# A change to a kernel

A Trainium2 kernel in Tile. Each change is traced through the code before it is run; then its result is given, and at the end why.

## The inputs

From the reference program:

~~~python
kernel_name = 'mk_perceiver_d1_seqx_r2_31ae89'
~~~

The reference program's inputs, by name, type and shape:

~~~text
x: float32 [16, 128, 512]
ctx_1024: float32 [16, 2048, 512]
L0_attn_Wq_down: float32 [512, 1024]
L0_attn_Wk_down: float32 [512, 1024]
L0_attn_Wv_down: float32 [512, 1024]
L0_attn_Wq_up_c: float32 [64, 16]
L0_attn_Wq_up_e: float32 [64, 16]
L0_attn_Wk_up_c: float32 [64, 16]
L0_attn_Wk_up_e: float32 [64, 16]
L0_attn_Wv_up: float32 [64, 32]
L0_attn_Wc: float32 [512, 512]
L0_ffn_Wr: float32 [8, 512]
L0_ffn_A: float32 [8, 64, 512]
L0_ffn_Bw: float32 [8, 512, 64]
~~~

## The kernel

This version passes the check below.

~~~python
import math
from contextlib import ExitStack
import numpy as np
import concourse.bass as bass
import concourse.tile as tile
from concourse import bacc, mybir
from concourse._compat import with_exitstack
from concourse.bass_utils import run_bass_kernel_spmd
F32 = mybir.dt.float32
AF = mybir.ActivationFunctionType
ALU = mybir.AluOpType
AX = mybir.AxisListType
PSUM = bass.MemoryType.PSUM
P = 128
B, S, V, D = 16, 128, 2048, 512
H, L, DH = 16, 64, 32
DE = DH // 2
E, R = 8, 64
KC = D // P
VC = V // 512
HC = H // 4
GB = 2
EPS = 1e-5
SCALE = 1.0 / math.sqrt(DH)
NEG = -1e30
C_ID, C_MASK, C_COS, C_SIN, C_BLK, C_RANK = 0, 128, 256, 272, 288, 292
C_N = 300
def constants():
    c = np.zeros((P, C_N), np.float32)
    c[:, C_ID : C_ID + P] = np.eye(P)
    c[:, C_MASK : C_MASK + P] = np.where(np.tril(np.ones((S, S), bool)), 0.0, NEG)
    inv = (1.0 / np.float32(10000.0) ** (np.arange(0, DE, 2, dtype=np.float32) / DE)).astype(np.float32)
    freqs = np.arange(S, dtype=np.float32)[:, None] * inv[None, :]
    emb = np.concatenate((freqs, freqs), axis=-1)
    c[:, C_COS : C_COS + DE] = np.cos(emb)
    c[:, C_SIN : C_SIN + DE] = np.sin(emb) * np.tile(np.array([-1.0, 1.0], np.float32), DE // 2)
    c[:, C_BLK : C_BLK + 4] = np.arange(P)[:, None] // 32 == np.arange(4)[None, :]
    c[:, C_RANK : C_RANK + E] = np.arange(E, 0, -1)
    return c
@with_exitstack
def perceiver_block(ctx: ExitStack, tc: tile.TileContext, io: dict, out: bass.AP):
    nc = tc.nc
    const = ctx.enter_context(tc.tile_pool(name="const", bufs=1))
    p1 = ctx.enter_context(tc.tile_pool(name="p1", bufs=1))
    p2 = ctx.enter_context(tc.tile_pool(name="p2", bufs=2))
    p3 = ctx.enter_context(tc.tile_pool(name="p3", bufs=3))
    p4 = ctx.enter_context(tc.tile_pool(name="p4", bufs=4))
    p6 = ctx.enter_context(tc.tile_pool(name="p6", bufs=6))
    ps_tr = ctx.enter_context(tc.tile_pool(name="ps_tr", bufs=3, space=PSUM))
    ps_sc = ctx.enter_context(tc.tile_pool(name="ps_sc", bufs=2, space=PSUM))
    ps_acc = ctx.enter_context(tc.tile_pool(name="ps_acc", bufs=3, space=PSUM))
    cst = const.tile([P, C_N], F32, name="cst")
    nc.sync.dma_start(cst, io["consts"])
    ident = cst[:, C_ID : C_ID + P]
    mhalf = const.tile([P, 1], F32, name="mhalf")
    nc.gpsimd.memset(mhalf, -0.5)
    def bank(pool, tag, name):
        return pool.tile([P, 512], F32, tag=tag, name=name)
    def layernorm(src, name):
        stats = p2.tile([P, 6], F32, tag="stats", name=f"st_{name}")
        nc.vector.bn_stats(stats, src)
        mv = p2.tile([P, 2], F32, tag="mv", name=f"mv_{name}")
        nc.vector.bn_aggr(mv, stats)
        rstd = p2.tile([P, 1], F32, tag="rstd", name=f"rs_{name}")
        nc.gpsimd.tensor_scalar_add(rstd, mv[:, 1:2], EPS)
        nc.gpsimd.tensor_tensor(rstd, rstd, mhalf, ALU.pow)
        h = p2.tile([P, D], F32, tag="h", name=f"h_{name}")
        nc.vector.tensor_scalar(h, src, mv[:, 0:1], rstd, ALU.subtract, ALU.mult)
        return h
    def transposed(src, dst, name):
        tr = bank(ps_tr, "tr", f"tr_{name}")
        for c in range(4):
            nc.tensor.transpose(tr[:, c * P : (c + 1) * P], src[:, c * P : (c + 1) * P], ident)
        nc.scalar.copy(dst, tr.rearrange("p (c t) -> p c t", c=4))
    w = {}
    def load_weights():
        for n in ("q", "k", "v"):
            w[n] = const.tile([P, KC, D], F32, name=f"w_{n}")
        w["c"] = const.tile([P, KC, D], F32, name="w_c")
        w["a"] = const.tile([P, KC, E * R], F32, name="w_a")
        w["b"] = const.tile([P, KC, D], F32, name="w_b")
        w["r"] = const.tile([P, KC, E], F32, name="w_r")
        for n in ("q", "k", "v"):
            up = const.tile([P, 2 * DH], F32, name=f"up_{n}")
            nc.vector.memset(up, 0.0)
            for j in range(2):
                rows, at = slice(j * L, (j + 1) * L), j * DH
                if n == "v":
                    nc.gpsimd.dma_start(up[rows, at : at + DH], io["Wv_up"])
                else:
                    nc.gpsimd.dma_start(up[rows, at : at + DE], io[f"W{n}_up_c"])
                    nc.gpsimd.dma_start(up[rows, at + DE : at + DH], io[f"W{n}_up_e"])
            down = []
            for g in range(2):
                pool, tag = ((p1, "att"), (p2, "sc"))[g] if n == "k" else (p6, "ctx")
                t = pool.tile([P, 4, D], F32, tag=tag, name=f"down_{n}_{g}")
                nc.gpsimd.dma_start(
                    t, io[f"W{n}_downT"][g * 512 : (g + 1) * 512].rearrange("(a p) c -> p a c", p=P)
                )
                down.append(t)
            for c in range(KC):
                ps = bank(ps_acc, "acc", f"fold_{n}_{c}")
                for pair in range(H // 2):
                    nc.tensor.matmul(
                        ps[:, pair * 2 * DH : (pair + 1) * 2 * DH],
                        down[pair // 4][:, pair % 4, c * P : (c + 1) * P],
                        up,
                        start=True,
                        stop=True,
                    )
                if c % 2:
                    nc.vector.tensor_copy(w[n][:, c, :], ps)
                else:
                    nc.scalar.copy(w[n][:, c, :], ps)
        nc.gpsimd.dma_start(w["c"], io["Wc"].rearrange("(c p) n -> p c n", p=P))
        nc.gpsimd.dma_start(w["a"], io["AT"].rearrange("(c p) n -> p c n", p=P))
        nc.gpsimd.dma_start(w["b"], io["BT"].rearrange("(c p) n -> p c n", p=P))
        nc.gpsimd.dma_start(w["r"], io["WrT"].rearrange("(c p) n -> p c n", p=P))
    state = {}
    group = {}
    waiting = []
    def front(b):
        x = p2.tile([P, D], F32, tag="x", name=f"x_{b}")
        nc.sync.dma_start(x, io["x"][b])
        cts = []
        for v in range(VC):
            ct = p6.tile([P, 4, D], F32, tag="ctx", name=f"ctx_{b}_{v}")
            nc.sync.dma_start(
                ct, io["ctx"][b, v * 512 : (v + 1) * 512].rearrange("(p j) d -> p j d", j=4)
            )
            cts.append(ct)
        h = layernorm(x, f"1_{b}")
        hT = p2.tile([P, KC, S], F32, tag="hT1", name=f"hT1_{b}")
        transposed(h, hT, f"1_{b}")
        yield
        sc = p2.tile([P, V], F32, tag="sc", name=f"sc_{b}")
        mx = p2.tile([P, VC], F32, tag="mx", name=f"mx_{b}")
        def turn(v, c):
            tr = bank(ps_tr, "tr", f"trc_{b}_{v}_{c}")
            for j in range(4):
                nc.tensor.transpose(
                    tr[:, j * P : (j + 1) * P], cts[v][:, j, c * P : (c + 1) * P], ident
                )
            t = p6.tile([P, 512], F32, tag="ctxT", name=f"ctxT_{b}_{v}_{c}")
            if c == 3:
                nc.vector.tensor_copy(t, tr)
            else:
                nc.scalar.copy(t, tr)
            return t
        order = [(v, c) for v in range(VC) for c in range(KC)]
        ahead = turn(*order[0])
        for i, (v, c) in enumerate(order):
            now = ahead
            if i + 1 < len(order):
                ahead = turn(*order[i + 1])
            if c == 0:
                ps = bank(ps_sc, "sc", f"psc_{b}_{v}")
            nc.tensor.matmul(ps, hT[:, c, :], now, start=(c == 0), stop=(c == KC - 1))
            if c == KC - 1:
                nc.vector.tensor_scalar(
                    sc[:, v * 512 : (v + 1) * 512], ps, 1.0, None, ALU.mult, ALU.max,
                    accum_out=mx[:, v : v + 1],
                )
            if c % 2:
                yield
        nm = p2.tile([P, 1], F32, tag="nm", name=f"nm_{b}")
        nc.vector.tensor_reduce(nm, mx, AX.X, ALU.max, negate=True)
        den = p2.tile([P, 1], F32, tag="den", name=f"den_{b}")
        nc.scalar.activation(sc, sc, AF.Exp, bias=nm, accum_out=den)
        rden = p2.tile([P, 1], F32, tag="rden", name=f"rden_{b}")
        nc.vector.reciprocal(rden, den)
        state[b] = (x, cts, sc, rden)
        yield
    def back(b):
        x, cts, sc, rden = state.pop(b)
        def turn(src, at, name):
            tr = bank(ps_tr, "tr", f"trp_{name}")
            for j in range(4):
                nc.tensor.transpose(
                    tr[:, j * P : (j + 1) * P], src[:, at + j * P : at + (j + 1) * P], ident
                )
            t = p3.tile([P, 4, P], F32, tag="pT", name=f"pT_{name}")
            nc.scalar.copy(t, tr.rearrange("p (j t) -> p j t", j=4))
            return t
        acc = bank(ps_acc, "acc", f"av_{b}")
        ahead = turn(sc, 0, f"{b}_0")
        for v in range(VC):
            now = ahead
            if v + 1 < VC:
                ahead = turn(sc, (v + 1) * 512, f"{b}_{v + 1}")
            for j in range(4):
                nc.tensor.matmul(
                    acc, now[:, j, :], cts[v][:, j, :],
                    start=(v == 0 and j == 0), stop=(v == VC - 1 and j == 3),
                )
            yield
        x1 = p2.tile([P, D], F32, tag="x1", name=f"x1_{b}")
        nc.vector.scalar_tensor_tensor(x1, acc, rden, x, ALU.mult, ALU.add)
        h = layernorm(x1, f"2_{b}")
        hT = p1.tile([P, KC, S], F32, tag="hT2", name=f"hT2_{b}")
        yield
        transposed(h, hT, f"2_{b}")
        qk = p1.tile([P, 2, D], F32, tag="qk", name=f"qk_{b}")
        vv = p1.tile([P, D], F32, tag="vv", name=f"vv_{b}")
        for i, n in enumerate(("q", "k", "v")):
            ps = bank(ps_acc, "acc", f"{n}_{b}")
            for c in range(KC):
                nc.tensor.matmul(ps, hT[:, c, :], w[n][:, c, :], start=(c == 0), stop=(c == KC - 1))
            nc.scalar.copy(vv if n == "v" else qk[:, i, :], ps)
            yield
        e = qk.rearrange("p i (h f) -> p (i h) f", f=DH)[:, :, DE:]
        turned = p1.tile([P, 2 * H, DE], F32, tag="turned", name=f"turned_{b}")
        for odd in range(2):
            nc.gpsimd.tensor_tensor(
                turned[:, :, odd::2],
                e[:, :, 1 - odd :: 2],
                cst[:, None, C_SIN + odd : C_SIN + DE : 2].to_broadcast([P, 2 * H, DE // 2]),
                ALU.mult,
            )
        nc.vector.tensor_tensor(
            e, e, cst[:, None, C_COS : C_COS + DE].to_broadcast([P, 2 * H, DE]), ALU.mult
        )
        nc.vector.tensor_tensor(e, e, turned, ALU.add)
        yield
        qT = p1.tile([P, HC, S], F32, tag="qT", name=f"qT_{b}")
        transposed(qk[:, 0, :], qT, f"q_{b}")
        trk = bank(ps_tr, "tr", f"trk_{b}")
        for c in range(HC):
            nc.tensor.transpose(trk[:, c * P : (c + 1) * P], qk[:, 1, c * P : (c + 1) * P], ident)
        yield
        att = p1.tile([P, H, S], F32, tag="att", name=f"att_{b}")
        for c in range(HC):
            kb = p2.tile([P, 4, S], F32, tag="kb", name=f"kb_{b}_{c}")
            nc.vector.tensor_tensor(
                kb,
                trk[:, None, c * P : (c + 1) * P].to_broadcast([P, 4, S]),
                cst[:, C_BLK : C_BLK + 4, None].to_broadcast([P, 4, S]),
                ALU.mult,
            )
            ps = bank(ps_sc, "sc", f"pss_{b}_{c}")
            nc.tensor.matmul(ps, qT[:, c, :], kb.rearrange("p h t -> p (h t)"), start=True, stop=True)
            nc.vector.tensor_tensor(
                att[:, 4 * c : 4 * c + 4, :],
                ps.rearrange("p (h t) -> p h t", h=4),
                cst[:, None, C_MASK : C_MASK + S].to_broadcast([P, 4, S]),
                ALU.add,
            )
            if c % 2:
                yield
        nmx = p2.tile([P, H], F32, tag="nmx", name=f"nmx_{b}")
        nc.vector.tensor_reduce(nmx, att, AX.X, ALU.max)
        nc.vector.tensor_scalar_mul(nmx, nmx, -SCALE)
        sm = p2.tile([P, H], F32, tag="sm", name=f"sm_{b}")
        rsm = p2.tile([P, H], F32, tag="rsm", name=f"rsm_{b}")
        for c in range(HC):
            for i in range(4 * c, 4 * c + 4):
                nc.scalar.activation(
                    att[:, i, :], att[:, i, :], AF.Exp,
                    bias=nmx[:, i : i + 1], scale=SCALE, accum_out=sm[:, i : i + 1],
                )
            hs = slice(4 * c, 4 * c + 4)
            nc.vector.reciprocal(rsm[:, hs], sm[:, hs])
            nc.vector.tensor_tensor(
                att[:, hs, :], att[:, hs, :], rsm[:, hs, None].to_broadcast([P, 4, S]), ALU.mult
            )
        yield
        flat = att.rearrange("p h t -> p (h t)")
        acc = bank(ps_acc, "acc", f"y_{b}")
        ahead = turn(flat, 0, f"a_{b}_0")
        for c in range(HC):
            now = ahead
            if c + 1 < HC:
                ahead = turn(flat, (c + 1) * 512, f"a_{b}_{c + 1}")
            for j in range(4):
                at = c * P + j * DH
                nc.tensor.matmul(
                    acc[j * DH : (j + 1) * DH, c * P : (c + 1) * P],
                    vv[:, at : at + DH], now[:, j, :], start=True, stop=True,
                )
            if c % 2:
                yield
        yT = p1.tile([P, HC, S], F32, tag="yT", name=f"yT_{b}")
        nc.scalar.copy(yT, acc.rearrange("p (c t) -> p c t", c=HC))
        acc = bank(ps_acc, "acc", f"o_{b}")
        for c in range(HC):
            nc.tensor.matmul(acc, yT[:, c, :], w["c"][:, c, :], start=(c == 0), stop=(c == HC - 1))
        x2 = p1.tile([P, D], F32, tag="x2", name=f"x2_{b}")
        nc.vector.tensor_tensor(x2, acc, x1, ALU.add)
        h = layernorm(x2, f"3_{b}")
        res = p4.tile([P, D], F32, tag="res", name=f"res_{b}")
        nc.gpsimd.tensor_tensor(res, x2, h, ALU.add)
        yield
        g = b % GB
        if g == 0:
            group["hT"] = p2.tile([P, KC, GB, S], F32, tag="hT3", name=f"hT3_{b}")
            group["res"] = []
        transposed(h, group["hT"][:, :, g, :], f"3_{b}")
        group["res"].append(res)
        yield
    def experts_in(b0):
        hT = group.pop("hT")
        lg = bank(ps_tr, "tr", f"lg_{b0}")
        for c in range(KC):
            nc.tensor.matmul(
                lg[:GB, :E], hT[:, c, :, 0], w["r"][:, c, :], start=(c == 0), stop=(c == KC - 1)
            )
        def small(n, tag):
            return p2.tile([GB, n], F32, tag=f"g_{tag}", name=f"g_{tag}_{b0}")
        rank = cst[:GB, C_RANK : C_RANK + E]
        z = small(E, "z")
        nc.vector.tensor_copy(z, lg[:GB, :E])
        top, first = [], []
        for n in range(2):
            m, key, k, one = small(1, f"m{n}"), small(E, f"key{n}"), small(1, f"k{n}"), small(E, f"one{n}")
            nc.vector.tensor_reduce(m, z, AX.X, ALU.max)
            nc.vector.scalar_tensor_tensor(key, z, m, rank, ALU.is_equal, ALU.mult)
            nc.vector.tensor_reduce(k, key, AX.X, ALU.max)
            nc.vector.tensor_scalar(one, rank, k, None, ALU.is_equal)
            top.append(m)
            first.append(one)
            if n == 0:
                rest = small(E, "rest")
                nc.vector.scalar_tensor_tensor(rest, one, -3e38, z, ALU.mult, ALU.add)
                z = rest
        nm, ex, dn = small(1, "nm"), small(1, "ex"), small(1, "dn")
        nc.vector.tensor_scalar_mul(nm, top[0], -1.0)
        nc.scalar.activation(ex, top[1], AF.Exp, bias=nm)
        nc.vector.tensor_scalar_add(dn, ex, 1.0)
        nc.vector.reciprocal(dn, dn)
        gate = small(E, "gate")
        nc.vector.scalar_tensor_tensor(gate, first[1], ex, first[0], ALU.mult, ALU.add)
        wide = p1.tile([GB, E, R], F32, tag="wide", name=f"wide_{b0}")
        nc.vector.tensor_scalar(
            wide, gate[:, :, None].to_broadcast([GB, E, R]), dn, None, ALU.mult
        )
        inner = []
        for half in range(2):
            ps = bank(ps_acc, "acc", f"mid_{b0}_{half}")
            for i in range(2):
                m = 2 * half + i
                for c in range(KC):
                    nc.tensor.matmul(
                        ps[:, i * GB * S : (i + 1) * GB * S],
                        w["a"][:, c, m * P : (m + 1) * P],
                        hT[:, c, :, :].rearrange("p g t -> p (g t)"),
                        start=(c == 0),
                        stop=(c == KC - 1),
                    )
            inner.append(ps)
        gp = bank(ps_tr, "tr", f"gp_{b0}")
        for m in range(KC):
            nc.tensor.matmul(
                gp[:, m * GB : (m + 1) * GB],
                wide.rearrange("b e r -> b (e r)")[:, m * P : (m + 1) * P],
                ident[:GB, :GB],
                start=True,
                stop=True,
            )
        gT = p2.tile([P, KC * GB], F32, tag="gT", name=f"gT_{b0}")
        nc.vector.tensor_copy(gT, gp[:, : KC * GB])
        mid = p1.tile([P, KC * GB, S], F32, tag="mid", name=f"mid_{b0}")
        for half, ps in enumerate(inner):
            at = slice(half * 2 * GB, (half + 1) * 2 * GB)
            nc.vector.tensor_tensor(
                mid[:, at, :],
                ps.rearrange("p (n t) -> p n t", t=S),
                gT[:, at, None].to_broadcast([P, 2 * GB, S]),
                ALU.mult,
            )
        waiting.append((b0, mid, group.pop("res")))
    def experts_out():
        b0, mid, res = waiting.pop()
        for g in range(GB):
            ps = bank(ps_acc, "acc", f"ffn_{b0}_{g}")
            for m in range(KC):
                nc.tensor.matmul(
                    ps, mid[:, m * GB + g, :], w["b"][:, m, :], start=(m == 0), stop=(m == KC - 1)
                )
            o = p2.tile([P, D], F32, tag="o", name=f"out_{b0}_{g}")
            nc.vector.tensor_tensor(o, ps, res[g], ALU.add)
            nc.gpsimd.dma_start(out[b0 + g], o)
    fill = (0, 0, 0, 1, 1, 0, 0, 0, 1, 1, 0, 1, 2, 0, 1, 1, 1)
    for _ in front(0):
        pass
    load_weights()
    for b in range(B):
        ahead = front(b + 1) if b + 1 < B else iter(())
        for i, _ in enumerate(back(b)):
            for _ in range(fill[i]):
                next(ahead, None)
        for _ in ahead:
            pass
        if b % GB == GB - 1:
            experts_in(b - GB + 1)
        elif waiting:
            experts_out()
    experts_out()
def kernel(**inputs):
    def laid(a):
        return np.ascontiguousarray(a)
    p = {k.removeprefix("L0_attn_").removeprefix("L0_ffn_"): np.asarray(v) for k, v in inputs.items()}
    arrays = {
        "x": laid(p["x"]),
        "ctx": laid(p["ctx_1024"]),
        "Wq_downT": laid(p["Wq_down"].T),
        "Wk_downT": laid(p["Wk_down"].T),
        "Wv_downT": laid(p["Wv_down"].T),
        "Wq_up_c": laid(p["Wq_up_c"]),
        "Wq_up_e": laid(p["Wq_up_e"]),
        "Wk_up_c": laid(p["Wk_up_c"]),
        "Wk_up_e": laid(p["Wk_up_e"]),
        "Wv_up": laid(p["Wv_up"]),
        "Wc": laid(p["Wc"]),
        "WrT": laid(p["Wr"].T),
        "AT": laid(p["A"].reshape(E * R, D).T),
        "BT": laid(p["Bw"].transpose(0, 2, 1).reshape(E * R, D)),
        "consts": constants(),
    }
    nc = bacc.Bacc("TRN2", target_bir_lowering=False, num_devices=1)
    io = {
        n: nc.dram_tensor(f"in_{n}_dram", a.shape, F32, kind="ExternalInput").ap()
        for n, a in arrays.items()
    }
    out = nc.dram_tensor("out_0_dram", (B, S, D), F32, kind="ExternalOutput").ap()
    with tile.TileContext(nc) as tc:
        perceiver_block(tc, io, out)
    r = run_bass_kernel_spmd(nc, [{f"in_{n}_dram": a for n, a in arrays.items()}], core_ids=[0])
    return r.results[0]["out_0_dram"]
~~~

## The check

Each version is built for the chip and then run in the instruction-level simulator with its race detector on. The run must end, and the outputs must be finite and agree with the reference within bounds. A version can fail by a data race, a semaphore race, a deadlock, NaN or inf, wrong values, a read of memory that it has not written, or a refusal by the build. The simulator fills memory that was never written with NaN and refuses most reads of bytes that still belong to an earlier tile. Tile gives a tile its slot at its first write; tiles of one tag take their slots in the order in which the code first writes them, while other ready work may be reordered; a deadlock over slots is found when the kernel is built.

## Change 1, to the kernel above

~~~diff
--- before.py
+++ after.py
@@ -7,10 +7,12 @@
 from concourse._compat import with_exitstack
 from concourse.bass_utils import run_bass_kernel_spmd
 F32 = mybir.dt.float32
+F32R = mybir.dt.float32r
 AF = mybir.ActivationFunctionType
 ALU = mybir.AluOpType
 AX = mybir.AxisListType
 PSUM = bass.MemoryType.PSUM
+DRAM = bass.MemoryType.DRAM
 P = 128
 B, S, V, D = 16, 128, 2048, 512
 H, L, DH = 16, 64, 32
@@ -19,12 +21,15 @@
 KC = D // P
 VC = V // 512
 HC = H // 4
-GB = 2
+GB = 4
 EPS = 1e-5
 SCALE = 1.0 / math.sqrt(DH)
 NEG = -1e30
-C_ID, C_MASK, C_COS, C_SIN, C_BLK, C_RANK = 0, 128, 256, 272, 288, 292
-C_N = 300
+C_ID, C_MASK, C_COS, C_SIN, C_RANK = 0, 128, 256, 272, 288
+C_N = 296
+POOL_T = (3, 7)
+POOL_N = (3, 7)
+AHEAD = 2
 def constants():
     c = np.zeros((P, C_N), np.float32)
     c[:, C_ID : C_ID + P] = np.eye(P)
@@ -34,55 +39,90 @@
     emb = np.concatenate((freqs, freqs), axis=-1)
     c[:, C_COS : C_COS + DE] = np.cos(emb)
     c[:, C_SIN : C_SIN + DE] = np.sin(emb) * np.tile(np.array([-1.0, 1.0], np.float32), DE // 2)
-    c[:, C_BLK : C_BLK + 4] = np.arange(P)[:, None] // 32 == np.arange(4)[None, :]
     c[:, C_RANK : C_RANK + E] = np.arange(E, 0, -1)
     return c
+class Split:
+    def __init__(self, hi, lo):
+        self.hi, self.lo = hi, lo
+    def __getitem__(self, at):
+        return Split(self.hi[at], self.lo[at])
+    def flat(self, pattern):
+        return Split(self.hi.rearrange(pattern), self.lo.rearrange(pattern))
 @with_exitstack
 def perceiver_block(ctx: ExitStack, tc: tile.TileContext, io: dict, out: bass.AP):
     nc = tc.nc
     const = ctx.enter_context(tc.tile_pool(name="const", bufs=1))
-    p1 = ctx.enter_context(tc.tile_pool(name="p1", bufs=1))
-    p2 = ctx.enter_context(tc.tile_pool(name="p2", bufs=2))
-    p3 = ctx.enter_context(tc.tile_pool(name="p3", bufs=3))
-    p4 = ctx.enter_context(tc.tile_pool(name="p4", bufs=4))
-    p6 = ctx.enter_context(tc.tile_pool(name="p6", bufs=6))
-    ps_tr = ctx.enter_context(tc.tile_pool(name="ps_tr", bufs=3, space=PSUM))
-    ps_sc = ctx.enter_context(tc.tile_pool(name="ps_sc", bufs=2, space=PSUM))
-    ps_acc = ctx.enter_context(tc.tile_pool(name="ps_acc", bufs=3, space=PSUM))
+    sb = ctx.enter_context(tc.tile_pool(name="sb", bufs=1))
+    ps = ctx.enter_context(tc.tile_pool(name="ps", bufs=1, space=PSUM))
+    dram = ctx.enter_context(tc.tile_pool(name="dram", bufs=1, space=DRAM))
+    BUFS = {
+        "stage": 4, "ctxT_hi": 2, "ctxT_lo": 2, "ctx_hi": 2, "ctx_lo": 2, "sc": 2,
+        "pT_hi": 2, "pT_lo": 2, "x": 3, "h": 1, "hT_hi": 2, "hT_lo": 2, "x1": 2, "f2k": 3,
+        "qk": 1, "qT_hi": 1, "qT_lo": 1, "att": 4, "aT": 2,
+    }
+    def new(tag, shape, name, dt=F32):
+        return sb.tile(shape, dt, tag=tag, name=name, bufs=BUFS.get(tag, 2))
+    PBUFS = {"tr": 3, "sc": 2, "acc": 3}
+    def bank(tag, name):
+        return ps.tile([P, 512], F32, tag=tag, name=name, bufs=PBUFS[tag])
+    def new_split(tag, shape, name):
+        return Split(
+            new(f"{tag}_hi", shape, f"{name}_hi", F32R), new(f"{tag}_lo", shape, f"{name}_lo", F32R)
+        )
+    def split(dst, src, low=None):
+        nc.scalar.copy(dst.hi, src)
+        (low or nc.vector).tensor_tensor(dst.lo, src, dst.hi.bitcast(F32), ALU.subtract)
+    def product(acc, a, b, start, stop):
+        nc.tensor.matmul(acc, a.hi, b.hi, start=start, stop=False)
+        nc.tensor.matmul(acc, a.hi, b.lo, start=False, stop=False)
+        nc.tensor.matmul(acc, a.lo, b.hi, start=False, stop=stop)
     cst = const.tile([P, C_N], F32, name="cst")
     nc.sync.dma_start(cst, io["consts"])
     ident = cst[:, C_ID : C_ID + P]
+    mask = cst[:, C_MASK : C_MASK + S]
     mhalf = const.tile([P, 1], F32, name="mhalf")
     nc.gpsimd.memset(mhalf, -0.5)
-    def bank(pool, tag, name):
-        return pool.tile([P, 512], F32, tag=tag, name=name)
+    kb = Split(
+        const.tile([P, HC, 4, S], F32R, name="kb_hi"), const.tile([P, HC, 4, S], F32R, name="kb_lo")
+    )
+    nc.gpsimd.memset(kb.hi.bitcast(F32), 0.0)
+    nc.gpsimd.memset(kb.lo.bitcast(F32), 0.0)
+    spill = dram.tile([B, S, D], F32, name="spill")
+    w_r = const.tile([P, KC, E], F32, name="w_r")
+    nc.gpsimd.dma_start(w_r, io["WrT"].rearrange("(c p) n -> p c n", p=P))
+    def small(n, tag, name, parts=P):
+        return new(tag, [parts, n], name)
     def layernorm(src, name):
-        stats = p2.tile([P, 6], F32, tag="stats", name=f"st_{name}")
+        stats = small(6, "stats", f"st_{name}")
         nc.vector.bn_stats(stats, src)
-        mv = p2.tile([P, 2], F32, tag="mv", name=f"mv_{name}")
+        mv = small(2, "mv", f"mv_{name}")
         nc.vector.bn_aggr(mv, stats)
-        rstd = p2.tile([P, 1], F32, tag="rstd", name=f"rs_{name}")
+        rstd = small(1, "rstd", f"rs_{name}")
         nc.gpsimd.tensor_scalar_add(rstd, mv[:, 1:2], EPS)
         nc.gpsimd.tensor_tensor(rstd, rstd, mhalf, ALU.pow)
-        h = p2.tile([P, D], F32, tag="h", name=f"h_{name}")
+        h = new("h", [P, D], f"h_{name}")
         nc.vector.tensor_scalar(h, src, mv[:, 0:1], rstd, ALU.subtract, ALU.mult)
         return h
-    def transposed(src, dst, name):
-        tr = bank(ps_tr, "tr", f"tr_{name}")
+    def turned(src, name, at=0):
+        tr = bank("tr", f"tr_{name}")
         for c in range(4):
-            nc.tensor.transpose(tr[:, c * P : (c + 1) * P], src[:, c * P : (c + 1) * P], ident)
-        nc.scalar.copy(dst, tr.rearrange("p (c t) -> p c t", c=4))
+            nc.tensor.transpose(
+                tr[:, c * P : (c + 1) * P], src[:, at + c * P : at + (c + 1) * P], ident
+            )
+        return tr
+    def blocks(tr):
+        return tr.rearrange("p (c t) -> p c t", c=4)
     w = {}
     def load_weights():
-        for n in ("q", "k", "v"):
-            w[n] = const.tile([P, KC, D], F32, name=f"w_{n}")
-        w["c"] = const.tile([P, KC, D], F32, name="w_c")
-        w["a"] = const.tile([P, KC, E * R], F32, name="w_a")
-        w["b"] = const.tile([P, KC, D], F32, name="w_b")
-        w["r"] = const.tile([P, KC, E], F32, name="w_r")
-        for n in ("q", "k", "v"):
-            up = const.tile([P, 2 * DH], F32, name=f"up_{n}")
-            nc.vector.memset(up, 0.0)
+        for n in "qkvc":
+            w[n] = Split(
+                const.tile([P, KC, D], F32R, name=f"w_{n}_hi", tag=f"w_{n}_hi", bufs=1),
+                const.tile([P, KC, D], F32R, name=f"w_{n}_lo", tag=f"w_{n}_lo", bufs=1),
+            ) if n != "c" else None
+        ups = {}
+        for n in "qkv":
+            up = ups[n] = const.tile([P, 2 * DH], F32, name=f"up_{n}")
+            nc.gpsimd.memset(up, 0.0)
             for j in range(2):
                 rows, at = slice(j * L, (j + 1) * L), j * DH
                 if n == "v":
@@ -90,264 +130,266 @@
                 else:
                     nc.gpsimd.dma_start(up[rows, at : at + DE], io[f"W{n}_up_c"])
                     nc.gpsimd.dma_start(up[rows, at + DE : at + DH], io[f"W{n}_up_e"])
+        for n in "qkv":
             down = []
-            for g in range(2):
-                pool, tag = ((p1, "att"), (p2, "sc"))[g] if n == "k" else (p6, "ctx")
-                t = pool.tile([P, 4, D], F32, tag=tag, name=f"down_{n}_{g}")
-                nc.gpsimd.dma_start(
+            for g, part in enumerate(("hi", "lo")):
+                t = const.tile([P, 4, D], F32, tag=f"w_c_{part}", name=f"down_{n}_{g}", bufs=1)
+                nc.sync.dma_start(
                     t, io[f"W{n}_downT"][g * 512 : (g + 1) * 512].rearrange("(a p) c -> p a c", p=P)
                 )
                 down.append(t)
+            yield
             for c in range(KC):
-                ps = bank(ps_acc, "acc", f"fold_{n}_{c}")
+                fold = bank("acc", f"fold_{n}_{c}")
                 for pair in range(H // 2):
                     nc.tensor.matmul(
-                        ps[:, pair * 2 * DH : (pair + 1) * 2 * DH],
+                        fold[:, pair * 2 * DH : (pair + 1) * 2 * DH],
                         down[pair // 4][:, pair % 4, c * P : (c + 1) * P],
-                        up,
+                        ups[n],
                         start=True,
                         stop=True,
                     )
-                if c % 2:
-                    nc.vector.tensor_copy(w[n][:, c, :], ps)
-                else:
-                    nc.scalar.copy(w[n][:, c, :], ps)
-        nc.gpsimd.dma_start(w["c"], io["Wc"].rearrange("(c p) n -> p c n", p=P))
-        nc.gpsimd.dma_start(w["a"], io["AT"].rearrange("(c p) n -> p c n", p=P))
-        nc.gpsimd.dma_start(w["b"], io["BT"].rearrange("(c p) n -> p c n", p=P))
-        nc.gpsimd.dma_start(w["r"], io["WrT"].rearrange("(c p) n -> p c n", p=P))
-    state = {}
-    group = {}
-    waiting = []
-    def front(b):
-        x = p2.tile([P, D], F32, tag="x", name=f"x_{b}")
+                split(w[n][:, c, :], fold)
+                yield
+        w["c"] = Split(
+            const.tile([P, KC, D], F32R, name="w_c_hi", tag="w_c_hi", bufs=1),
+            const.tile([P, KC, D], F32R, name="w_c_lo", tag="w_c_lo", bufs=1),
+        )
+        for i in range(2):
+            t = new("stage", [P, 2, D], f"wc_{i}")
+            nc.sync.dma_start(t, io["Wc"].rearrange("(c p) n -> p c n", p=P)[:, 2 * i : 2 * i + 2])
+            split(w["c"][:, 2 * i : 2 * i + 2, :], t)
+        yield
+    class Stream:
+        def __init__(self, tag, source, pool_parts):
+            self.tag, self.source, self.pool_parts = tag, source, pool_parts
+            self.ready, self.n = {}, 0
+        def get(self, k):
+            while self.n < min(k + 1 + AHEAD, 2 * VC * B):
+                i = self.n
+                t = new("stage", [P, 2, 512], f"{self.tag}_st_{i}")
+                nc.sync.dma_start(t, self.source(*divmod(i, 2 * VC)))
+                s = new_split(self.tag, [P, 2, 512], f"{self.tag}_{i}")
+                split(s, t, nc.gpsimd if i % (2 * VC) in self.pool_parts else None)
+                self.ready[i] = s
+                self.n += 1
+            return self.ready.pop(k)
+    def source_T(b, i):
+        v, half = divmod(i, 2)
+        return io["ctxT"][b, half * 256 : (half + 1) * 256, v * 512 : (v + 1) * 512].rearrange(
+            "(c p) n -> p c n", p=P
+        )
+    def source_N(b, i):
+        return io["ctx"][b, i * 256 : (i + 1) * 256].rearrange("(j p) d -> p j d", p=P)
+    stream_T = Stream("ctxT", source_T, POOL_T)
+    stream_N = Stream("ctx", source_N, POOL_N)
+    state, tokens = {}, {}
+    def scores(b):
+        x = new("x", [P, D], f"x_{b}")
         nc.sync.dma_start(x, io["x"][b])
-        cts = []
+        h = layernorm(x, f"1_{b}")
+        hT = new_split("hT", [P, KC, S], f"hT1_{b}")
+        split(hT, blocks(turned(h, f"1_{b}")))
+        yield
+        sc = new("sc", [P, V], f"sc_{b}")
+        mx = small(VC, "mx", f"mx_{b}")
         for v in range(VC):
-            ct = p6.tile([P, 4, D], F32, tag="ctx", name=f"ctx_{b}_{v}")
-            nc.sync.dma_start(
-                ct, io["ctx"][b, v * 512 : (v + 1) * 512].rearrange("(p j) d -> p j d", j=4)
-            )
-            cts.append(ct)
-        h = layernorm(x, f"1_{b}")
-        hT = p2.tile([P, KC, S], F32, tag="hT1", name=f"hT1_{b}")
-        transposed(h, hT, f"1_{b}")
-        yield
-        sc = p2.tile([P, V], F32, tag="sc", name=f"sc_{b}")
-        mx = p2.tile([P, VC], F32, tag="mx", name=f"mx_{b}")
-        def turn(v, c):
-            tr = bank(ps_tr, "tr", f"trc_{b}_{v}_{c}")
-            for j in range(4):
-                nc.tensor.transpose(
-                    tr[:, j * P : (j + 1) * P], cts[v][:, j, c * P : (c + 1) * P], ident
-                )
-            t = p6.tile([P, 512], F32, tag="ctxT", name=f"ctxT_{b}_{v}_{c}")
-            if c == 3:
-                nc.vector.tensor_copy(t, tr)
-            else:
-                nc.scalar.copy(t, tr)
-            return t
-        order = [(v, c) for v in range(VC) for c in range(KC)]
-        ahead = turn(*order[0])
-        for i, (v, c) in enumerate(order):
-            now = ahead
-            if i + 1 < len(order):
-                ahead = turn(*order[i + 1])
-            if c == 0:
-                ps = bank(ps_sc, "sc", f"psc_{b}_{v}")
-            nc.tensor.matmul(ps, hT[:, c, :], now, start=(c == 0), stop=(c == KC - 1))
-            if c == KC - 1:
-                nc.vector.tensor_scalar(
-                    sc[:, v * 512 : (v + 1) * 512], ps, 1.0, None, ALU.mult, ALU.max,
-                    accum_out=mx[:, v : v + 1],
-                )
-            if c % 2:
+            acc = bank("sc", f"psc_{b}_{v}")
+            for half in range(2):
+                ct = stream_T.get((b * VC + v) * 2 + half)
+                for j in range(2):
+                    c = 2 * half + j
+                    product(acc, hT[:, c, :], ct[:, j, :], c == 0, c == KC - 1)
+                if half == 1:
+                    nc.vector.tensor_scalar(
+                        sc[:, v * 512 : (v + 1) * 512], acc, 1.0, None, ALU.mult, ALU.max,
+                        accum_out=mx[:, v : v + 1],
+                    )
                 yield
-        nm = p2.tile([P, 1], F32, tag="nm", name=f"nm_{b}")
+        nm = small(1, "nm", f"nm_{b}")
         nc.vector.tensor_reduce(nm, mx, AX.X, ALU.max, negate=True)
-        den = p2.tile([P, 1], F32, tag="den", name=f"den_{b}")
+        den = small(1, "den", f"den_{b}")
         nc.scalar.activation(sc, sc, AF.Exp, bias=nm, accum_out=den)
-        rden = p2.tile([P, 1], F32, tag="rden", name=f"rden_{b}")
+        rden = small(1, "rden", f"rden_{b}")
         nc.vector.reciprocal(rden, den)
-        state[b] = (x, cts, sc, rden)
-        yield
-    def back(b):
-        x, cts, sc, rden = state.pop(b)
-        def turn(src, at, name):
-            tr = bank(ps_tr, "tr", f"trp_{name}")
-            for j in range(4):
-                nc.tensor.transpose(
-                    tr[:, j * P : (j + 1) * P], src[:, at + j * P : at + (j + 1) * P], ident
-                )
-            t = p3.tile([P, 4, P], F32, tag="pT", name=f"pT_{name}")
-            nc.scalar.copy(t, tr.rearrange("p (j t) -> p j t", j=4))
-            return t
-        acc = bank(ps_acc, "acc", f"av_{b}")
-        ahead = turn(sc, 0, f"{b}_0")
+        state[b] = (x, sc, rden)
+        yield
+    def gather(b):
+        x, sc, rden = state.pop(b)
+        def turn(v):
+            pT = new_split("pT", [P, 4, P], f"pT_{b}_{v}")
+            split(pT, blocks(turned(sc, f"p_{b}_{v}", v * 512)))
+            return pT
+        acc = bank("acc", f"av_{b}")
+        ahead = turn(0)
+        yield
         for v in range(VC):
             now = ahead
-            if v + 1 < VC:
-                ahead = turn(sc, (v + 1) * 512, f"{b}_{v + 1}")
-            for j in range(4):
-                nc.tensor.matmul(
-                    acc, now[:, j, :], cts[v][:, j, :],
-                    start=(v == 0 and j == 0), stop=(v == VC - 1 and j == 3),
-                )
-            yield
-        x1 = p2.tile([P, D], F32, tag="x1", name=f"x1_{b}")
+            for half in range(2):
+                ct = stream_N.get((b * VC + v) * 2 + half)
+                for j in range(2):
+                    n = 2 * half + j
+                    product(
+                        acc, now[:, n, :], ct[:, j, :],
+                        v == 0 and n == 0, v == VC - 1 and n == 3,
+                    )
+                if half == 0 and v + 1 < VC:
+                    ahead = turn(v + 1)
+                yield
+        x1 = new("x1", [P, D], f"x1_{b}")
         nc.vector.scalar_tensor_tensor(x1, acc, rden, x, ALU.mult, ALU.add)
+        tokens[b] = x1
+        yield
+    def attend(b):
+        x1 = tokens.pop(b)
         h = layernorm(x1, f"2_{b}")
-        hT = p1.tile([P, KC, S], F32, tag="hT2", name=f"hT2_{b}")
-        yield
-        transposed(h, hT, f"2_{b}")
-        qk = p1.tile([P, 2, D], F32, tag="qk", name=f"qk_{b}")
-        vv = p1.tile([P, D], F32, tag="vv", name=f"vv_{b}")
-        for i, n in enumerate(("q", "k", "v")):
-            ps = bank(ps_acc, "acc", f"{n}_{b}")
+        hT = new_split("hT", [P, KC, S], f"hT2_{b}")
+        yield
+        split(hT, blocks(turned(h, f"2_{b}")))
+        yield
+        qk = new("qk", [P, 2, D], f"qk_{b}")
+        vv = new("f2k", [P, D], f"vv_{b}")
+        for i, n in enumerate("qkv"):
+            acc = bank("acc", f"{n}_{b}")
             for c in range(KC):
-                nc.tensor.matmul(ps, hT[:, c, :], w[n][:, c, :], start=(c == 0), stop=(c == KC - 1))
-            nc.scalar.copy(vv if n == "v" else qk[:, i, :], ps)
-            yield
-        e = qk.rearrange("p i (h f) -> p (i h) f", f=DH)[:, :, DE:]
-        turned = p1.tile([P, 2 * H, DE], F32, tag="turned", name=f"turned_{b}")
-        for odd in range(2):
-            nc.gpsimd.tensor_tensor(
-                turned[:, :, odd::2],
-                e[:, :, 1 - odd :: 2],
-                cst[:, None, C_SIN + odd : C_SIN + DE : 2].to_broadcast([P, 2 * H, DE // 2]),
-                ALU.mult,
-            )
-        nc.vector.tensor_tensor(
-            e, e, cst[:, None, C_COS : C_COS + DE].to_broadcast([P, 2 * H, DE]), ALU.mult
-        )
-        nc.vector.tensor_tensor(e, e, turned, ALU.add)
-        yield
-        qT = p1.tile([P, HC, S], F32, tag="qT", name=f"qT_{b}")
-        transposed(qk[:, 0, :], qT, f"q_{b}")
-        trk = bank(ps_tr, "tr", f"trk_{b}")
+                product(acc, hT[:, c, :], w[n][:, c, :], c == 0, c == KC - 1)
+                if c == 1:
+                    yield
+            nc.scalar.copy(vv if n == "v" else qk[:, i, :], acc)
+            if n == "k":
+                e = qk.rearrange("p i (h f) -> p (i h) f", f=DH)[:, :, DE:]
+                rot = new("f2k", [P, 2 * H, DE], f"rot_{b}")
+                for odd in range(2):
+                    nc.gpsimd.tensor_tensor(
+                        rot[:, :, odd::2],
+                        e[:, :, 1 - odd :: 2],
+                        cst[:, None, C_SIN + odd : C_SIN + DE : 2].to_broadcast([P, 2 * H, DE // 2]),
+                        ALU.mult,
+                    )
+                nc.vector.tensor_tensor(
+                    e, e, cst[:, None, C_COS : C_COS + DE].to_broadcast([P, 2 * H, DE]), ALU.mult
+                )
+                nc.vector.tensor_tensor(e, e, rot, ALU.add)
+            yield
+        qT = new_split("qT", [P, HC, S], f"qT_{b}")
+        split(qT, blocks(turned(qk[:, 0, :], f"q_{b}")))
+        kT = blocks(turned(qk[:, 1, :], f"k_{b}"))
+        for j in range(4):
+            rows = slice(j * DH, (j + 1) * DH)
+            split(kb[rows, :, j, :], kT[rows])
+        yield
+        nmx = small(H, "nmx", f"nmx_{b}")
+        sm = small(H, "sm", f"sm_{b}")
+        rsm = small(H, "rsm", f"rsm_{b}")
+        atts = []
         for c in range(HC):
-            nc.tensor.transpose(trk[:, c * P : (c + 1) * P], qk[:, 1, c * P : (c + 1) * P], ident)
-        yield
-        att = p1.tile([P, H, S], F32, tag="att", name=f"att_{b}")
-        for c in range(HC):
-            kb = p2.tile([P, 4, S], F32, tag="kb", name=f"kb_{b}_{c}")
-            nc.vector.tensor_tensor(
-                kb,
-                trk[:, None, c * P : (c + 1) * P].to_broadcast([P, 4, S]),
-                cst[:, C_BLK : C_BLK + 4, None].to_broadcast([P, 4, S]),
-                ALU.mult,
-            )
-            ps = bank(ps_sc, "sc", f"pss_{b}_{c}")
-            nc.tensor.matmul(ps, qT[:, c, :], kb.rearrange("p h t -> p (h t)"), start=True, stop=True)
-            nc.vector.tensor_tensor(
-                att[:, 4 * c : 4 * c + 4, :],
-                ps.rearrange("p (h t) -> p h t", h=4),
-                cst[:, None, C_MASK : C_MASK + S].to_broadcast([P, 4, S]),
-                ALU.add,
-            )
-            if c % 2:
-                yield
-        nmx = p2.tile([P, H], F32, tag="nmx", name=f"nmx_{b}")
-        nc.vector.tensor_reduce(nmx, att, AX.X, ALU.max)
-        nc.vector.tensor_scalar_mul(nmx, nmx, -SCALE)
-        sm = p2.tile([P, H], F32, tag="sm", name=f"sm_{b}")
-        rsm = p2.tile([P, H], F32, tag="rsm", name=f"rsm_{b}")
-        for c in range(HC):
-            for i in range(4 * c, 4 * c + 4):
+            acc = bank("sc", f"pss_{b}_{c}")
+            product(acc, qT[:, c, :], kb[:, c].flat("p h t -> p (h t)"), True, True)
+            att = new("att", [P, 4, S], f"att_{b}_{c}")
+            hs = slice(4 * c, 4 * c + 4)
+            for i in range(4):
+                nc.vector.tensor_tensor_reduce(
+                    att[:, i, :], acc[:, i * S : (i + 1) * S], mask, 1.0, -3e38, ALU.add, ALU.max,
+                    accum_out=nmx[:, 4 * c + i : 4 * c + i + 1],
+                )
+            nc.vector.tensor_scalar_mul(nmx[:, hs], nmx[:, hs], -SCALE)
+            for i in range(4):
+                at = 4 * c + i
                 nc.scalar.activation(
                     att[:, i, :], att[:, i, :], AF.Exp,
-                    bias=nmx[:, i : i + 1], scale=SCALE, accum_out=sm[:, i : i + 1],
-                )
-            hs = slice(4 * c, 4 * c + 4)
+                    bias=nmx[:, at : at + 1], scale=SCALE, accum_out=sm[:, at : at + 1],
+                )
             nc.vector.reciprocal(rsm[:, hs], sm[:, hs])
-            nc.vector.tensor_tensor(
-                att[:, hs, :], att[:, hs, :], rsm[:, hs, None].to_broadcast([P, 4, S]), ALU.mult
-            )
-        yield
-        flat = att.rearrange("p h t -> p (h t)")
-        acc = bank(ps_acc, "acc", f"y_{b}")
-        ahead = turn(flat, 0, f"a_{b}_0")
+            nc.gpsimd.tensor_tensor(
+                att, att, rsm[:, hs, None].to_broadcast([P, 4, S]), ALU.mult
+            )
+            atts.append(att)
+            yield
+        acc = bank("acc", f"y_{b}")
         for c in range(HC):
-            now = ahead
-            if c + 1 < HC:
-                ahead = turn(flat, (c + 1) * 512, f"a_{b}_{c + 1}")
+            aT = new("aT", [P, 4, S], f"aT_{b}_{c}")
+            nc.scalar.copy(
+                aT, blocks(turned(atts[c].rearrange("p h t -> p (h t)"), f"a_{b}_{c}"))
+            )
             for j in range(4):
                 at = c * P + j * DH
                 nc.tensor.matmul(
                     acc[j * DH : (j + 1) * DH, c * P : (c + 1) * P],
-                    vv[:, at : at + DH], now[:, j, :], start=True, stop=True,
-                )
-            if c % 2:
-                yield
-        yT = p1.tile([P, HC, S], F32, tag="yT", name=f"yT_{b}")
-        nc.scalar.copy(yT, acc.rearrange("p (c t) -> p c t", c=HC))
-        acc = bank(ps_acc, "acc", f"o_{b}")
+                    vv[:, at : at + DH], aT[:, j, :], start=True, stop=True,
+                )
+            yield
+        yT = new_split("hT", [P, HC, S], f"yT_{b}")
+        split(yT, blocks(acc))
+        acc = bank("acc", f"o_{b}")
+        yield
         for c in range(HC):
-            nc.tensor.matmul(acc, yT[:, c, :], w["c"][:, c, :], start=(c == 0), stop=(c == HC - 1))
-        x2 = p1.tile([P, D], F32, tag="x2", name=f"x2_{b}")
+            product(acc, yT[:, c, :], w["c"][:, c, :], c == 0, c == HC - 1)
+        x2 = new("f2k", [P, D], f"x2_{b}")
         nc.vector.tensor_tensor(x2, acc, x1, ALU.add)
-        h = layernorm(x2, f"3_{b}")
-        res = p4.tile([P, D], F32, tag="res", name=f"res_{b}")
-        nc.gpsimd.tensor_tensor(res, x2, h, ALU.add)
-        yield
-        g = b % GB
-        if g == 0:
-            group["hT"] = p2.tile([P, KC, GB, S], F32, tag="hT3", name=f"hT3_{b}")
-            group["res"] = []
-        transposed(h, group["hT"][:, :, g, :], f"3_{b}")
-        group["res"].append(res)
-        yield
-    def experts_in(b0):
-        hT = group.pop("hT")
-        lg = bank(ps_tr, "tr", f"lg_{b0}")
+        nc.gpsimd.dma_start(spill[b], x2)
+        yield
+    def load_experts():
+        for n, tag, key in (("a", "ctxT", "AT"), ("b", "ctx", "BT")):
+            w[n] = []
+            for i in range(2):
+                t = new("stage", [P, 2, D], f"w{n}_{i}")
+                nc.sync.dma_start(t, io[key].rearrange("(c p) n -> p c n", p=P)[:, 2 * i : 2 * i + 2])
+                s = new_split(tag, [P, 2, D], f"w_{n}_{i}")
+                split(s, t)
+                w[n].append(s)
+    def experts(b0):
+        hT = Split(
+            new("sc", [P, KC, GB, S], f"hT3_hi_{b0}", F32R), new("sc", [P, KC, GB, S], f"hT3_lo_{b0}", F32R)
+        )
+        first = small(KC * GB, "first", f"first_{b0}")
+        res = []
+        for g in range(GB):
+            x2 = new("x", [P, D], f"x3_{b0}_{g}")
+            nc.sync.dma_start(x2, spill[b0 + g])
+            h = layernorm(x2, f"3_{b0}_{g}")
+            r = new("att", [P, D], f"res_{b0}_{g}")
+            nc.gpsimd.tensor_tensor(r, x2, h, ALU.add)
+            res.append(r)
+            split(hT[:, :, g, :], blocks(turned(h, f"3_{b0}_{g}")))
+            yield
+        first = first.rearrange("p (c g) -> p c g", c=KC)
+        nc.gpsimd.tensor_tensor(
+            first, hT.hi[:, :, :, 0].bitcast(F32), hT.lo[:, :, :, 0].bitcast(F32), ALU.add
+        )
+        lg = bank("tr", f"lg_{b0}")
         for c in range(KC):
             nc.tensor.matmul(
-                lg[:GB, :E], hT[:, c, :, 0], w["r"][:, c, :], start=(c == 0), stop=(c == KC - 1)
-            )
-        def small(n, tag):
-            return p2.tile([GB, n], F32, tag=f"g_{tag}", name=f"g_{tag}_{b0}")
+                lg[:GB, :E], first[:, c, :], w_r[:, c, :], start=(c == 0), stop=(c == KC - 1)
+            )
+        def tiny(n, tag):
+            return new(f"g_{tag}", [GB, n], f"g_{tag}_{b0}")
         rank = cst[:GB, C_RANK : C_RANK + E]
-        z = small(E, "z")
+        z = tiny(E, "z")
         nc.vector.tensor_copy(z, lg[:GB, :E])
-        top, first = [], []
+        top, best = [], []
         for n in range(2):
-            m, key, k, one = small(1, f"m{n}"), small(E, f"key{n}"), small(1, f"k{n}"), small(E, f"one{n}")
+            m, key, k, one = tiny(1, f"m{n}"), tiny(E, f"key{n}"), tiny(1, f"k{n}"), tiny(E, f"one{n}")
             nc.vector.tensor_reduce(m, z, AX.X, ALU.max)
             nc.vector.scalar_tensor_tensor(key, z, m, rank, ALU.is_equal, ALU.mult)
             nc.vector.tensor_reduce(k, key, AX.X, ALU.max)
             nc.vector.tensor_scalar(one, rank, k, None, ALU.is_equal)
             top.append(m)
-            first.append(one)
+            best.append(one)
             if n == 0:
-                rest = small(E, "rest")
+                rest = tiny(E, "rest")
                 nc.vector.scalar_tensor_tensor(rest, one, -3e38, z, ALU.mult, ALU.add)
                 z = rest
-        nm, ex, dn = small(1, "nm"), small(1, "ex"), small(1, "dn")
+        nm, ex, dn = tiny(1, "nm"), tiny(1, "ex"), tiny(1, "dn")
         nc.vector.tensor_scalar_mul(nm, top[0], -1.0)
         nc.scalar.activation(ex, top[1], AF.Exp, bias=nm)
         nc.vector.tensor_scalar_add(dn, ex, 1.0)
         nc.vector.reciprocal(dn, dn)
-        gate = small(E, "gate")
-        nc.vector.scalar_tensor_tensor(gate, first[1], ex, first[0], ALU.mult, ALU.add)
-        wide = p1.tile([GB, E, R], F32, tag="wide", name=f"wide_{b0}")
-        nc.vector.tensor_scalar(
-            wide, gate[:, :, None].to_broadcast([GB, E, R]), dn, None, ALU.mult
-        )
-        inner = []
-        for half in range(2):
-            ps = bank(ps_acc, "acc", f"mid_{b0}_{half}")
-            for i in range(2):
-                m = 2 * half + i
-                for c in range(KC):
-                    nc.tensor.matmul(
-                        ps[:, i * GB * S : (i + 1) * GB * S],
-                        w["a"][:, c, m * P : (m + 1) * P],
-                        hT[:, c, :, :].rearrange("p g t -> p (g t)"),
-                        start=(c == 0),
-                        stop=(c == KC - 1),
-                    )
-            inner.append(ps)
-        gp = bank(ps_tr, "tr", f"gp_{b0}")
+        gate = tiny(E, "gate")
+        nc.vector.scalar_tensor_tensor(gate, best[1], ex, best[0], ALU.mult, ALU.add)
+        wide = new("x1", [GB, E, R], f"wide_{b0}")
+        nc.vector.tensor_scalar(wide, gate[:, :, None].to_broadcast([GB, E, R]), dn, None, ALU.mult)
+        yield
+        gp = bank("tr", f"gp_{b0}")
         for m in range(KC):
             nc.tensor.matmul(
                 gp[:, m * GB : (m + 1) * GB],
@@ -356,45 +398,66 @@
                 start=True,
                 stop=True,
             )
-        gT = p2.tile([P, KC * GB], F32, tag="gT", name=f"gT_{b0}")
+        gT = small(KC * GB, "gT", f"gT_{b0}")
         nc.vector.tensor_copy(gT, gp[:, : KC * GB])
-        mid = p1.tile([P, KC * GB, S], F32, tag="mid", name=f"mid_{b0}")
-        for half, ps in enumerate(inner):
-            at = slice(half * 2 * GB, (half + 1) * 2 * GB)
+        mid = []
+        for m in range(KC):
+            if m % 2 == 0:
+                pair = Split(
+                    new("stage", [P, 2, GB, S], f"mid_hi_{b0}_{m}", F32R),
+                    new("stage", [P, 2, GB, S], f"mid_lo_{b0}_{m}", F32R),
+                )
+            acc = bank("sc", f"mid_{b0}_{m}")
+            for c in range(KC):
+                product(
+                    acc,
+                    w["a"][c // 2][:, c % 2, m * P : (m + 1) * P],
+                    hT[:, c].flat("p g t -> p (g t)"),
+                    c == 0,
+                    c == KC - 1,
+                )
+            gated = new("f2k", [P, GB, S], f"gated_{b0}_{m}")
             nc.vector.tensor_tensor(
-                mid[:, at, :],
-                ps.rearrange("p (n t) -> p n t", t=S),
-                gT[:, at, None].to_broadcast([P, 2 * GB, S]),
+                gated,
+                acc.rearrange("p (g t) -> p g t", g=GB),
+                gT[:, m * GB : (m + 1) * GB, None].to_broadcast([P, GB, S]),
                 ALU.mult,
             )
-        waiting.append((b0, mid, group.pop("res")))
-    def experts_out():
-        b0, mid, res = waiting.pop()
+            split(pair[:, m % 2], gated)
+            mid.append(pair[:, m % 2])
+            yield
         for g in range(GB):
-            ps = bank(ps_acc, "acc", f"ffn_{b0}_{g}")
+            acc = bank("acc", f"ffn_{b0}_{g}")
             for m in range(KC):
-                nc.tensor.matmul(
-                    ps, mid[:, m * GB + g, :], w["b"][:, m, :], start=(m == 0), stop=(m == KC - 1)
-                )
-            o = p2.tile([P, D], F32, tag="o", name=f"out_{b0}_{g}")
-            nc.vector.tensor_tensor(o, ps, res[g], ALU.add)
+                product(acc, mid[m][:, g, :], w["b"][m // 2][:, m % 2, :], m == 0, m == KC - 1)
+            o = new("x1", [P, D], f"out_{b0}_{g}")
+            nc.vector.tensor_tensor(o, acc, res[g], ALU.add)
             nc.gpsimd.dma_start(out[b0 + g], o)
-    fill = (0, 0, 0, 1, 1, 0, 0, 0, 1, 1, 0, 1, 2, 0, 1, 1, 1)
-    for _ in front(0):
-        pass
-    load_weights()
+            yield
+    def together(*parts):
+        parts = [[g, n, 0] for g, n in parts]
+        while parts:
+            p = min(parts, key=lambda p: (p[2] + 0.5) / p[1])
+            p[2] += 1
+            if next(p[0], parts) is parts:
+                parts.remove(p)
+    def drain(g):
+        for _ in g:
+            pass
+    folding = load_weights()
+    together((scores(0), 10), (folding, 16))
+    together((scores(1), 10), (gather(0), 10))
     for b in range(B):
-        ahead = front(b + 1) if b + 1 < B else iter(())
-        for i, _ in enumerate(back(b)):
-            for _ in range(fill[i]):
-                next(ahead, None)
-        for _ in ahead:
-            pass
-        if b % GB == GB - 1:
-            experts_in(b - GB + 1)
-        elif waiting:
-            experts_out()
-    experts_out()
+        parts = [(attend(b), 20)]
+        if b + 1 < B:
+            parts.append((gather(b + 1), 10))
+        if b + 2 < B:
+            parts.append((scores(b + 2), 10))
+        together(*parts)
+        if b == B - 2:
+            load_experts()
+    for b0 in range(0, B, GB):
+        drain(experts(b0))
 def kernel(**inputs):
     def laid(a):
         return np.ascontiguousarray(a)
@@ -402,6 +465,7 @@
     arrays = {
         "x": laid(p["x"]),
         "ctx": laid(p["ctx_1024"]),
+        "ctxT": laid(p["ctx_1024"].transpose(0, 2, 1)),
         "Wq_downT": laid(p["Wq_down"].T),
         "Wk_downT": laid(p["Wk_down"].T),
         "Wv_downT": laid(p["Wv_down"].T),
~~~

### Trace

1. The diff in order.
 - Constants: `F32R` and `DRAM` added, `GB` goes 2 to 4, the block mask column is dropped, `C_RANK` becomes 288, `C_N` 296.
 - `Split`, `split` and `product`: each fp32 operand becomes an F32R hi and lo pair, and each matmul becomes three.
 - Pools: one SBUF pool `sb` with `BUFS`, one PSUM pool with `PBUFS` tr 3, sc 2, acc 3, and a DRAM tile `spill`.
 - `kb` is a constant tile, zeroed once; `w_r` is loaded early.
 - `layernorm` writes tag `h`, now `"h": 1`; `turned` takes a `tr` bank.
 - `load_weights` becomes a generator that stages `down` in the `w_c` slots.
 - `Stream` feeds `ctxT` and `ctx` through `stage`, with `AHEAD = 2`.
 - `front`/`back` become `scores`, `gather` and `attend`; the experts run after all batches, from `spill`.
 - `together` interleaves the generators; the host adds `ctxT`.

2. PSUM is 3 + 2 + 3 = 8 banks of `[P, 512]` fp32, exactly the 8 banks of 2 KiB.
SBUF constants: `cst` 1184, `kb` 16384, eight weight halves 65536, `w_r` 128, `up` 768 and `mhalf` 4, in all 84004 bytes.
Large tags: `stage`, the two `ctxT`, the two `ctx` and `sc` are 16384 each, 65536; `pT` 8192; `x` 6144; `h` 2048; `hT` 8192; `x1` 4096; `f2k` 6144; `qk` 4096; `qT` 4096; `att` 8192; `aT` 4096. That makes 120832.
Small tags add about 1272 bytes, or some 2000 with 32-byte padding. The total is near 207000, against about 208 KiB. It fits.

3. Constants and shapes. No use of `C_BLK` remains. `C_RANK : C_RANK + E` is 288 to 296, inside `C_N`.
With `GB = 4`, `hT[:, c].flat("p g t -> p (g t)")` is 512 columns, one bank. `pair` is 2·4·128·4 = 4096 bytes, the `stage` size, and `hT3_hi` is 8192, the `sc` size. These agree.

4. Operands. `product` starts with hi·hi, then adds hi·lo and lo·hi, dropping only lo·lo; each of the three has F32R on both sides.
`split` reads PSUM on ScalarE and VectorE. GpSimdE is passed as `low` only for a staged SBUF tile, so no GpSimdE operand lies in PSUM.
VectorE's second operand in the split is SBUF, so one PSUM input at most. In `tensor_tensor_reduce`, `acc` is PSUM and `mask` is SBUF, the same. The Trainium skill allows one PSUM input.

5. Who writes `kb`? Off-diagonal blocks: the two `memset` calls. Diagonal blocks: `split(kb[rows, :, j, :], kT[rows])` with rows 0, 32, 64, 96, before the products in `attend`. All bytes are covered.
`spill[b]` is written by `nc.gpsimd.dma_start(spill[b], x2)` and read in `experts` through the same tile, so Tile tracks it. Every row has a writer.

6. `AHEAD = 2` against two `ctxT` slots. Trip k = 0 of `get` splits tiles 0, 1 and 2 before the first product; tile 2 needs tile 0's slot. Does product 0 depend on split 2?
It reads `hT` and tile 0, both earlier in code, and writes an `sc` bank. The products follow `get` with no `yield` between, so product 0 can run while split 2 waits.
Middle trip k = 10: split 12 waits for product 10, the same shape. Last trip: `min(k + 1 + AHEAD, 2 * VC * B)` stops at 128. This closes.

7. The end. `load_experts()` runs after b = 14, when `stream_T` ended with `scores(15)` in trip 13 and `stream_N` with `gather(15)` in trip 14. Two splits per weight fill the two slots of each half, and nothing later takes those tags. The four `mid` halves of a group fill the four `stage` slots and are freed by its ffn products. No fault there.

8. `together` by hand for b = 0: `attend(0)` with 20, `gather(1)` with 10, `scores(2)` with 10.
The first keys are 0.5/20 = 0.025, 0.05, 0.05, so `attend(0)` steps first and its key becomes 1.5/20 = 0.075. Then `gather(1)` steps at 0.05, then `scores(2)` at 0.05. Only then does `attend(0)` take its second step, at 0.075.

9. What those steps emit.
 - `attend(0)` step 1: `h = layernorm(x1, f"2_{b}")` writes `h_2_0`, then `yield` before any transpose of it.
 - `gather(1)` step 1: `turn(0)` transposes `sc_1` into bank `tr_p_1_0`.
 - `scores(2)` step 1: `layernorm(x, f"1_{b}")` writes `h_1_2`, and `split(hT, blocks(turned(h, f"1_{b}")))` transposes it into bank `tr_1_2`.
 - `attend(0)` step 2: `split(hT, blocks(turned(h, f"2_{b}")))` transposes `h_2_0` into bank `tr_2_0`.

10. With `"h": 1`, can `h_1_2` get its slot?
It needs the release of `h_2_0`, whose readers are the transposes into `tr_2_0`, later in code. Could they run first, as in step 6?
They are the first writes of `tr_2_0`. Tiles of one tag are first written in code order, and `tr_1_2` comes before `tr_2_0` under tag `tr`. The first write of `tr_1_2` reads `h_1_2`.
So `h_1_2` waits for the `tr_2_0` transposes, these wait behind the first write of `tr_1_2`, and that waits for `h_1_2`. The cycle closes on itself.

11. Does a free `tr` bank break it? Three banks exist, but the order within the tag holds whether or not one is free.
Could `h_1_2` be written before `h_2_0`? Tag `h` has the same order, and `h_2_0` is first in code.
Do earlier trips meet it? `scores(0)` with folding and `scores(1)` with `gather(0)` have no `attend`, and `scores` transposes its `h` in the same step. The first meeting is b = 0, and it recurs in each trip with `b + 2 < B`. In the passing code tag `h` has two buffers in `p2`.

12. Other places, briefly. `hT2_0` is requested in step 1 but written in step 2, so it takes its `hT` slot then, after `hT1_2`. In `f2k`, `vv` is first written after `rot`; three slots hold both and `x2`.
The F32 `bitcast` zeroing of an F32R tile depends on builder checks that the printed lines do not show.

13. Ranking: the cycle over the single `h` slot and the ordered `tr` tag is certain on every schedule and appears during slot allocation, in the build. Space, PSUM count, stream lookahead and shapes all close. The forecast is a deadlock over slots found when the kernel is built.

Verdict before the run: it deadlocks (chance of passing: 7 in 100).

### Result

The version deadlocked.

~~~text
DeadlockException: Deadlock detected!
Tile ctx_10_hi_735 (needed by I-737, InstTensorCopy from kernel.py::73) is waiting for a slot of tag 'ctx_hi' of pool 'sb' (bufs=2); all of that tag's slots are held by ctx_8_hi_633, ctx_9_hi_658.
Tile ctxT_18_hi_759 (needed by I-761, InstTensorCopy from kernel.py::73) is waiting for a slot of tag 'ctxT_hi' of pool 'sb' (bufs=2); all of that tag's slots are held by ctxT_16_hi_621, ctxT_17_hi_645.
Tile h_1_2_706 (needed by I-707, InstTensorScalarPtr from kernel.py::104) is waiting for a slot of tag 'h' of pool 'sb' (bufs=1); all of that tag's slots are held by h_2_0_683.
Tile ctx_st_12_827 (needed by I-828, InstDMACopy from kernel.py::171) is waiting for a slot of tag 'stage' of pool 'sb' (bufs=4); all of that tag's slots are held by ctxT_st_18_757, ctxT_st_19_795, ctx_st_10_733, ctx_st_11_783.
Tile x_4_1673 (needed by I-1674, InstDMACopy from kernel.py::189) is waiting for a slot of tag 'x' of pool 'sb' (bufs=3); all of that tag's slots are held by x_1_397, x_2_697, x_3_1185.
If the tiles on a line above must be live at the same time, raise bufs= for their tag or give some of them another tag.
  line 489, in kernel: with tile.TileContext(nc) as tc:
~~~

## Trying a fix

Step 10 found this fault. The message's h line ties to it: h_1_2_706, needed by I-707 at line 104, waits because h_2_0_683 holds the only slot, bufs=1. The ctx, ctxT, stage and x lines show waits of stream and input tiles.

~~~diff
--- before.py
+++ after.py
@@ -58,5 +58,5 @@
     BUFS = {
         "stage": 4, "ctxT_hi": 2, "ctxT_lo": 2, "ctx_hi": 2, "ctx_lo": 2, "sc": 2,
-        "pT_hi": 2, "pT_lo": 2, "x": 3, "h": 1, "hT_hi": 2, "hT_lo": 2, "x1": 2, "f2k": 3,
+        "pT_hi": 2, "pT_lo": 2, "x": 3, "h": 2, "hT_hi": 2, "hT_lo": 2, "x1": 2, "f2k": 3,
         "qk": 1, "qT_hi": 1, "qT_lo": 1, "att": 4, "aT": 2,
     }
~~~

With two slots, h_1_2 is written while h_2_0 is live, so tr_1_2 and then tr_2_0 can be filled; no third h tile comes before both are read. The extra 2048 bytes bring about 206850 to about 208900, under about 212,800. The other tags hold no more live tiles than slots in code order, apart from the stream lookahead closed in step 6. Hidden risks are the F32R bitcasts and accuracy, not yet tested by a run. Chance of passing: 82 in 100.

The patched version passed the check.

The run confirms that a second `h` slot is enough; it was the only line changed, though the patched version was not run on a chip. It cures the fault for the check and adds no ordering. The interleaving, the split operands and the stream lookahead all stay, so it costs 2048 bytes per partition and takes back only the cut of tag `h` from two slots to one. The pass does not measure the accuracy margin, and no printed line shows another tag to mend.

## Why change 1 failed

The rule that decides is the stated build rule: tiles of one tag are first written in code order, even while a bank is free. A slot must therefore not wait for a read that this order places behind its own next user. Two things protected these lines before: tag `h` had two slots, and `fill` emitted the first step of `front` before `h_2` of the current batch was written.

On a chip. The build stops while the instructions are being ordered, so no program exists and nothing reaches a chip.

The trace in hindsight. The forecast was right, by the right cause; steps 8 to 10 decided it, and the keys 0.025, 0.05, 0.05, 0.075 recount correctly.

Step 1 is too broad in "each matmul becomes three": the fold, `y`, `lg` and `gp` matmuls stay single fp32 ones, which changes nothing in the forecast. The recounts hold: 84004 and 120832 bytes, 1272 for the small tags, 8 PSUM banks, and tiles 0, 1 and 2 at the first `get`.

Step 12 left the F32R `bitcast` zeroing to unseen builder checks. The failing result does not settle that question, but the patched version passes with those lines unchanged, so the check accepts them. Step 6's lookahead is supported the same way: the patch leaves the two slots of `ctxT` and `ctx` and `AHEAD = 2` as they are.

The recurrence in step 11 follows from the code and was not seen in a run, since the build stopped at the first meeting.

To carry over. When generators are interleaved and one yields between writing a tile and its last read, list the first writes of every shared tag in emission order. Where the live tiles hold all the slots of a tag, check that no other generator needs one of those slots in an instruction ordered before the read that releases it.
